# A change to a kernel

A Trainium2 kernel in raw Bass. Each change is traced through the code before it is run; then its result is given, and at the end why.

## The inputs

From the reference program:

~~~python
kernel_name = 'mk_adj_ffn_d1_adj_r2_80bec1'
~~~

The reference program's inputs, by name, type and shape:

~~~text
x: float32 [2048, 512]
adj: float32 [2048, 2048]
L0_gnn_adj_scaling_factor: float32 []
L0_gnn_weight: float32 [512, 512]
L0_gnn_wgt_alpha: float32 []
L0_gnn_act_alpha: float32 []
L0_gnn_act_alpha2: float32 []
L0_ffn_Wr: float32 [512, 16]
L0_ffn_br: float32 [16]
L0_ffn_W1: float32 [16, 512, 512]
L0_ffn_b1: float32 [16, 512]
L0_ffn_g1: float32 [16, 512]
L0_ffn_be1: float32 [16, 512]
L0_ffn_W2: float32 [16, 512, 512]
L0_ffn_b2: float32 [16, 512]
~~~

## The kernel

This version passes the check below. Parts that the changes do not touch are left out, as marked.

~~~python
from contextlib import ExitStack
from itertools import product
import numpy as np
import concourse.bass as bass
from concourse import mybir
ALU = mybir.AluOpType
ACT = mybir.ActivationFunctionType
F32 = mybir.dt.float32
F32R = mybir.dt.float32r
I32 = mybir.dt.int32
AX_X = mybir.AxisListType.X
P = 128
# ... lines 13 to 18 left out
SLOTS = (TOP * N - E) // P + E
# ... lines 20 to 27 left out
ROW = D + E
# ... lines 29 to 97 left out
    before = (np.arange(E)[None, None, :] < mine[:, :, None]) * ~ahead[:, :, None]
# ... lines 99 to 131 left out
def gnn_moe_program(nc, x, adj_steps, gnn_w, scalars, wr, br, w1, b1, g1, be1, w2, b2, consts, xn_rows, bias_dram, out):
    with ExitStack() as ctx:
# ... lines 134 to 216 left out
        e_xg = place("e_xg", [P, ROW], F32)
        e_h_hat = e_xg[:, 0:D]
# ... lines 219 to 225 left out
        xg = place("xg", [P, 2, ROW], F32)
        xg1 = place("xg1", [P, ROW], F32)
# ... lines 228 to 246 left out
        xg0 = place("xg0", [P, ROW], F32)
# ... lines 248 to 253 left out
        def w_part(n, low, e, c):
            at = PART_AT[n][low] * (C * D) + c * D
            return w_split[:, e % 2 * (4 * C * D) + at:e % 2 * (4 * C * D) + at + D] if isinstance(e, int) else \
                w_split[:, bass.ds((e & 1) * (4 * C * D) + at, D)]
        def w_parts(n, low, e, first=0, count=C):
            at = PART_AT[n][low] * (C * D) + first * D
            return w_split[:, e % 2 * (4 * C * D) + at:e % 2 * (4 * C * D) + at + count * D] if isinstance(e, int) else \
# ... lines 261 to 328 left out
        gate_ok = sem("gate_ok")
# ... lines 330 to 332 left out
        gathered = [sem(f"gathered{i}") for i in range(2)]
        first_in = [sem(f"first_in{i}") for i in range(2)]
# ... lines 335 to 363 left out
        e_h_tp = sem("e_h_tp")
# ... lines 365 to 406 left out
        def _(sp):
# ... lines 408 to 485 left out
            sp.wait_ge(gate_ok, 1)
# ... lines 487 to 498 left out
        def _(pool):
# ... lines 500 to 522 left out
            pool.wait_ge(tables_in, 16)
            for h in range(2):
                pool.dma_start(out[N + h * P // 2:N + (h + 1) * P // 2, :], k_sb[h * P // 2:(h + 1) * P // 2, 0:D]
                               ).then_inc(scattered[h], 16)
            for dst, name in ((tri_r, "tri"), (ones_r, "ones"), (ident_r, "ident"), (first_r, "first_rank"),
                              (word_r, "word_of")):
                ins = pool.tensor_copy(dst[:, :], const(name))
            ins.then_inc(rounded, 1)
            def tile_rstd(t):
                pool.wait_ge(mid_ok, t + 1)
                own.link(pool.tensor_scalar(rstd[:, t, 1:2], mv[:, t, 1:2], LN_EPS, None, ALU.add))
                own.link(pool.tensor_tensor(rstd[:, t, 0:1], rstd[:, t, 1:2], neg_half, ALU.pow))
                ins = pool.tensor_scalar(rstd[:, t, 1:2], mv[:, t, 0:1], rstd[:, t, 0:1], -1.0, ALU.mult, ALU.mult)
                ins.then_inc(mid_rstd, 1)
            def last_rstd(t):
                pool.wait_ge(mid_ok, t + 1)
                own.link(pool.tensor_scalar(rstd[:, t, 1:2], mv[:, t, 1:2], LN_EPS, None, ALU.add))
                pool.tensor_tensor(rstd[:, t, 0:1], rstd[:, t, 1:2], neg_half, ALU.pow).then_inc(mid_rstd, 1)
            def dense_gates(b):
                t0, n = GATED[b]
                tiles = slice(t0, t0 + n)
                first, second = (gates[:, 2 + k, tiles].unsqueeze(2).to_broadcast([P, n, E]) for k in range(2))
                if b < 3:
                    pool.wait_ge(gate_parts, b + 1)
                pool.tensor_tensor(scratch[:, tiles, :], mask[:, 1, tiles, :], second, ALU.mult)
                own.link(pool.tensor_tensor(dense[:, tiles, :], mask[:, 0, tiles, :], first, ALU.mult))
                pool.tensor_tensor(dense[:, tiles, :], dense[:, tiles, :], scratch[:, tiles, :], ALU.add).then_inc(dense_ok, 1)
            def last_gates():
                t0, n = GATED[3]
                tiles = slice(t0, t0 + n)
                pool.wait_ge(exp_ok, 5)
                own.link(pool.tensor_scalar(gates[:, 2, tiles], gates[:, 1, tiles], 1.0, None, ALU.add))
                own.link(pool.tensor_tensor(gates[:, 2, tiles], gates[:, 2, tiles], const("minus_one").to_broadcast([P, n]), ALU.pow))
                own.link(pool.tensor_tensor(gates[:, 3, tiles], gates[:, 1, tiles], gates[:, 2, tiles], ALU.mult))
            def row_hits(b, first, last):
                pool.wait_ge(placed_ok, b + 1)
                if not b:
                    pool.wait_ge(split_lo[0], 1)
                if b in (1, 2):
                    pool.wait_ge(table_mm, b)
                if b >= 3:
                    pool.wait_ge(adj_mm, STEPS + WINDOWS + 1)
                for j in range(first, last):
                    ins = pool.tensor_scalar(hit_sets[HIT_SET[b]][1][:, j, :], const("minus_row"),
                                             where_f[:, b % 2, 0, j % 2, j // 2:j // 2 + 1], None, ALU.is_equal)
                if last == (2 if b == 4 else 2 * BATCHES[b][1]):
                    ins.then_inc(rows_hit, 1)
            def early_gather():
                for i in range(2):
                    pool.wait_ge(mid_out[i], 16 * EARLY_TILES)
                pool.wait_ge(gates_out, 32)
                pool.wait_ge(e_tok_ok, 1)
                pool.indirect_dma_start(e_xg[:, :], None, xn_rows[0:EARLY_TILES * P, :],
                                        bass.IndirectOffsetOnAxis(ap=e_tok[:, 0:1], axis=0)).then_inc(e_in, 16)
                pool.indirect_dma_start(xg0[:, :], None, xn_rows[0:EARLY_TILES * P, :],
                                        bass.IndirectOffsetOnAxis(ap=e_tok[:, 1:2], axis=0)).then_inc(first_in[0], 16)
            def early_rstd():
                pool.wait_ge(e_var, 1)
                own.link(pool.tensor_tensor(e_small[:, 9:10], e_small[:, 8:9], neg_half, ALU.pow))
                pool.tensor_scalar(e_small[:, 10:11], e_small[:, 6:7], e_small[:, 9:10], -1.0, ALU.mult, ALU.mult
                                   ).then_inc(e_rstd, 1)
            def early_scatter():
                pool.wait_ge(e_y_ok, 1)
                pool.indirect_dma_start(
                    out, bass.IndirectOffsetOnAxis(ap=e_tok[:, 2:3], axis=0),
                    e_y, None, compute_op=ALU.add).then_inc(e_scattered, 16)
            for t in range(T - 1):
                tile_rstd(t)
                if t in DENSE_BEHIND:
                    dense_gates(DENSE_BEHIND[t])
                if t in ROWS_BEHIND:
                    row_hits(*ROWS_BEHIND[t])
                if t == T - 4:
                    early_gather()
            last_rstd(T - 1)
            row_hits(3, 0, 4)
            early_rstd()
            row_hits(3, 4, 6)
            last_gates()
            pool.wait_ge(picked, 5)
# ... lines 603 to 609 stand in the diff
            for i in range(2):
                pool.wait_ge(mid_out[i], 16 * T)
            pool.wait_ge(gates_out, 16 * len(GATED))
            pool.wait_ge(tok_ok, 1)
            def slot_rstd(s, par):
                pool.wait_ge(h_var, s + 1)
                pool.tensor_tensor(h_rs[:, par, 0:1], h_rs[:, par, 2:3], neg_half, ALU.pow).then_inc(h_rstd, 1)
            gather(1)
# ... lines 618 to 623 stand in the diff
                pool.wait_ge(gate_ok, s + 4)
                gather(s + 5)
            def add_rows(at, par):
                pool.sem_inc(pool_turn, 1)
                pool.indirect_dma_start(
                    out, bass.IndirectOffsetOnAxis(ap=at, axis=0),
                    y_sb[:, par, :], None, compute_op=ALU.add).then_inc(scattered[par], 16)
            def give(s, start):
                pool.wait_ge(scattered[s % 2], s // 2 * 16 + 16)
                pool.wait_ge(scattered[1 - s % 2], start * 16 + (s + 1) // 2 * 16)
# ... lines 634 to 641 stand in the diff
            fetch(1)
            pool.wait_ge(e_scattered, 16)
            give(0, 1)
            def pool_pair(j):
                earlier, word = load_begins(pool, j - 1), load_begins(pool, j)
                for s in (2 * j, 2 * j + 1):
                    slot_rstd(s + 1, (s + 1) % 2)
                    fetch(s)
                    give(s - 1, (word & 1) if s % 2 else (earlier >> 1))
            for j in range(1, SURE + 1):
                pool_pair(j)
            for b in range(BLOCKS):
                with pool.If(rest > SURE + b * 4):
                    for j in range(SURE + b * 4 + 1, SURE + b * 4 + 5):
                        with pool.If(rest > j - 1):
                            pool_pair(j)
            def give_last(back, done, starts):
                par = (3 - back) % 2
                pool.wait_ge(scattered[par], done)
                pool.wait_ge(scattered[1 - par], starts)
                pool.wait_ge(y_ok, rest * 2 + (4 + back))
                add_rows(idx_s[:, back:back + 1], par)
            pool.tensor_copy(idx_s[:, :], scat_i[:, bass.ds(rest * 2 + 1, 3)]).then_inc(idx_ok, 1)
            earlier, word = load_begins(pool, rest), load_begins(pool, rest + 1)
            slot_rstd(rest * 2 + 3, 1)
            pool.wait_ge(idx_ok, 1)
            give_last(0, rest * 16 + 16, (earlier >> 1) * 16 + rest * 16 + 16)
            give_last(1, rest * 16 + 32, (word & 1) * 16 + rest * 16 + 16)
            give_last(2, rest * 16 + 32, (word >> 1) * 16 + rest * 16 + 32)
        @block.scalar
        def _(act):
            def hi_step(par, arrived, before):
                act.wait_ge(adj_in[par], arrived)
                if before is not None:
                    act.wait_ge(adj_mm, before + 1)
                act.activation(adj_hi[:, par, :], adj_raw[:, par, :], ACT.Copy, scale=small[:, 0:1]).then_inc(adj_hi_ok, 1)
            def scale_x(t):
                act.wait_ge(x_rstd, t + 1)
                if t >= 2:
                    act.wait_ge(xq_t, t - 1)
                act.activation(xq[:, t % 2, :], x_sb[:, t, :], ACT.Identity, scale=rstd[:, t, 0:1],
                               bias=rstd[:, t, 1:2]).then_inc(x_scaled, 1)
            def scale_w(c):
                act.activation(gw_raw[:, c * D:(c + 1) * D], gw_raw[:, c * D:(c + 1) * D], ACT.Identity,
                               scale=small[:, 20:21], bias=small[:, 21:22]).then_inc(w_scaled, 1)
            def g_hi(t, par):
                act.wait_ge(xq_t, t + 1)
                act.activation(xq_hi[:, par, :], side_bank(par), ACT.Copy, bias=-MAGIC).then_inc(xq_hi_ok, 1)
            def g_relu(t, par):
                act.wait_ge(sup_mm, t + 1)
                if t >= 2:
                    act.wait_ge(sup_ok, t - 1)
                act.activation(relu_sb[:, par, :], side_bank(2 + par), ACT.Relu, scale=small[:, 5:6]).then_inc(relu_ok, 1)
            def norm_xn(t):
                act.wait_ge(mid_rstd, t + 1)
                if t >= 2:
                    act.wait_ge(xn_tp, t - 1)
                    act.wait_ge(mid_out[t % 2], 32 * (t // 2))
                act.activation(xn[:, t % 2, :], x_sb[:, t, :], ACT.Identity, scale=rstd[:, t, 0:1],
                               bias=rstd[:, t, 1:2]).then_inc(xn_ok, 1)
            def store_xn(t):
                act.dma_start(out[t * P:(t + 1) * P, :], x_sb[:, t, :]).then_inc(mid_out[t % 2], 16)
                if t == T - 1:
                    act.wait_ge(last_xn_ok, 1)
                else:
                    act.wait_ge(xn_ok, t + 1)
                act.dma_start(xn_rows[t * P:(t + 1) * P, 0:D], xn[:, t % 2, :]).then_inc(mid_out[t % 2], 16)
            def finish_t(t):
                act.wait_ge(xn_tp, t + 1)
                act.activation(xn_t[:, t % 2, :], norm_bank(t), ACT.Copy).then_inc(xn_t_ok, 1)
            scale_x(0)
            act.wait_ge(w_rstd, 1)
            scale_w(0)
            scale_x(1)
            g_hi(0, 0)
            scale_w(1)
            scale_w(2)
            scale_w(3)
            g_hi(1, 1)
            scale_x(2)
            scale_x(3)
            for m in range(STEPS):
                for t in (2 * m, 2 * m + 1):
                    g_relu(t, t % 2)
                    if t + 2 < T:
                        g_hi(t + 2, t % 2)
                    if t + 4 < T:
                        scale_x(t + 4)
                    if t == 2 * m:
                        hi_step(m % 2, 16 * (m // 2 + 1), None if m < 2 else m - 1)
            act.wait_ge(tables_in, 16)
            def gate_exp(b):
                t0, n = BATCHES[b]
                act.wait_ge(gate_d, b + 1)
                act.activation(gates[:, 1, t0:t0 + n], gates[:, 0, t0:t0 + n], ACT.Exp).then_inc(exp_ok, 1)
            def early_hi(e, n):
                act.wait_ge(raw_in[n], 32 * (e + 1) + 32 * (e and n))
                if e:
                    for i in range(2):
                        act.wait_ge(mid_out[i], 32 * (2 if n == 0 else 6))
                act.activation(w_parts(n, 0, e), w_raw[:, n, e, :], ACT.Copy).then_inc(split_hi[n], 1)
            def early_x_hi():
                act.wait_ge(e_x_tp, 1)
                act.activation(e_x_hi[:, :], e_x_ps, ACT.Copy).then_inc(e_x_hi_ok, 1)
                act.activation(e_gate[:, :], e_xg[:, D:D + 1], ACT.Copy)
            def early_h_hat():
                act.wait_ge(e_rstd, 1)
                act.activation(e_h_hat, e_h_ps, ACT.Identity, scale=e_small[:, 9:10], bias=e_small[:, 10:11]
                               ).then_inc(e_h_hat_ok, 1)
            def early_seed():
                act.wait_ge(raw_in[1], 64)
                act.wait_ge(acc_read, T)
                act.activation(e_y_ps, bias_rows2[:, 0:D], ACT.Copy).then_inc(e_seeded, 1)
            def early_gelu():
                act.wait_ge(e_h_tp, 1)
                for c in range(C):
                    ins = act.activation(e_g[:, c * P:(c + 1) * P], e_h_t_ps[:, c * P:(c + 1) * P], ACT.Gelu,
                                         scale=g1_sb[:, c:c + 1], bias=be1_sb[:, c:c + 1])
                ins.then_inc(e_gelu_ok, 1)
                act.wait_ge(e_gelu_ok, 1)
                act.activation(e_g_hi[:, :], e_g[:, :], ACT.Copy).then_inc(e_g_hi_ok, 1)
            def early_gated():
                act.wait_ge(e_mm2, 1)
                act.activation(e_y, e_y_ps, ACT.Copy, scale=e_gate[:, 0:1]).then_inc(e_y_ok, 1)
            for w in range(WINDOWS):
                n = STEPS + w
                hi_step(n % 2, 16 * (n // 2 + 1), n - 1)
                if w == 4:
                    finish_t(2)
                for t in range(T):
                    if normed_in(t) == w:
                        norm_xn(t)
                        store_xn(t)
                for t in range(T):
                    if copied_in(t) == w and t != 2:
                        finish_t(t)
                for b in range(3):
                    if w == CHOOSE_IN[b] + 1:
                        gate_exp(b)
                if w in EARLY_HI_IN:
                    early_hi(*EARLY_HI_IN[w])
                if w == EARLY_ROWS_AFTER // 2 + 1:
                    early_x_hi()
            def slot_x_hi(s, par):
# ... lines 786 to 792 stand in the diff
            store_xn(T - 2)
            gate_exp(3)
            finish_t(T - 2)
            act.wait_ge(small_in, 64)
            act.wait_ge(last_xn_ok, 1)
            store_xn(T - 1)
            finish_t(T - 1)
            early_seed()
            early_h_hat()
            slot_x_hi(0, 0)
            slot_gate(0, 0, 1)
            gate_exp(4)
            act.preload_act_table(ACT.Gelu)
            early_gelu()
            act.wait_ge(table_mm, 4)
            act.activation(tab_rows[:, :], table_ps, ACT.Copy).then_inc(tab_rows_ok, 1)
            act.wait_ge(table_mm, len(BATCHES))
            act.activation(tab_sb[:, :, :], table_t_ps, ACT.Copy).then_inc(tab_ok, 1)
            early_hi(1, 1)
            def gated(n, par, landed):
                act.wait_ge(mm2, n + 1)
                act.wait_ge(scattered[par], landed)
                act.activation(y_sb[:, par, :], y_ps(par), ACT.Copy, scale=gate[:, bass.ds(n + 1, 1)]).then_inc(y_ok, 1)
            def split_next(n, e, start):
                with act.If(start == 1):
                    at = bass.ds(((e + 1) & 1) * (C * D), C * D)
                    act.wait_ge(raw_in[n], e * 48 + 96)
                    act.activation(w_parts(n, 0, e + 1), w_raw[:, n, :, :].rearrange("p a n -> p (a n)")[:, at],
                                   ACT.Copy).then_inc(split_hi[n], 1)
            early_gated()
            act.wait_ge(table_ok, 1)
            word = load_plan(act, 0)
            rest = act.value_load(pairs[0:1, 0:1], min_val=E // 2 - 2, max_val=SLOTS // 2 - 2)
            slot_x_hi(1, 1)
            slot_gate(1, 1, expert_in(word, 1))
            def slot_gelu(s, par, e):
                act.wait_ge(h_tp, s + 1)
                for c in range(C):
                    ins = act.activation(g_sb[:, par, c * P:(c + 1) * P], ht_ps(par)[:, c * P:(c + 1) * P],
                                         ACT.Gelu, scale=g1_sb[:, bass.ds(e * C + c, 1)],
                                         bias=be1_sb[:, bass.ds(e * C + c, 1)])
                ins.then_inc(gelu_ok, 1)
                act.wait_ge(gelu_ok, s + 1)
                act.activation(gt_hi[:, par, :], g_sb[:, par, :], ACT.Copy).then_inc(g_hi_ok, 1)
            def slot_seed(s, par, e):
                act.wait_ge(raw_in[1], e * 48 + 48)
                act.wait_ge(y_ok, s + 1)
                act.activation(y_ps(par), bias_rows2[:, bass.ds((e & 3) * D, D)], ACT.Copy).then_inc(y_seeded, 1)
            def slot(s, par, word, landed, last=False):
                e_s, e_a = expert_in(word, par), expert_in(word, par + 2)
                slot_seed(s, par, e_s)
                slot_gelu(s, par, e_s)
                if not last:
                    slot_x_hi(s + 3, 1 - par)
                    slot_gate(s + 3, 1 - par, expert_in(word, par + 3))
                gated(s - 1, 1 - par, landed)
                if not last:
                    split_next(0, e_a, starts_in(word, par + 2))
                split_next(1, e_s, starts_in(word, par))
            act.sem_inc(y_ok, 2)
            act.wait_ge(y_cleared, 2)
            slot_seed(0, 0, expert_in(word, 0))
            slot_gelu(0, 0, expert_in(word, 0))
            slot_x_hi(2, 0)
            slot_gate(2, 0, expert_in(word, 2))
            slot_x_hi(3, 1)
            slot_gate(3, 1, expert_in(word, 3))
            split_next(0, expert_in(word, 2), starts_in(word, 2))
            split_next(1, expert_in(word, 0), starts_in(word, 0))
            slot(1, 1, word, 16)
            def act_pair(j):
                word = load_plan(act, j)
                for par in range(2):
                    slot(j * 2 + par, par, word, j * 16 + 16 * par)
            with act.Fori(1, SURE + 1) as j:
                act_pair(j)
            with act.Fori(0, BLOCKS) as b:
                with act.If(b * 4 < rest - SURE):
                    with act.Fori(0, 4) as i:
                        with act.If(b * 4 + i < rest - SURE):
                            act_pair(b * 4 + i + (SURE + 1))
            word = load_plan(act, rest + 1)
            for par in range(2):
                slot(rest * 2 + (2 + par), par, word, rest * 16 + (16 + 16 * par), last=True)
            gated(rest * 2 + 3, 1, rest * 16 + 32)
            for par in range(2):
                act.wait_ge(gathered[par], rest * 16 + 16 * (3 - par))
            for i in range(2):
                act.wait_ge(scattered[i], rest * 16 + 48)
            act.sem_inc(all_landed, 1)
        @block.vector
        def _(dve):
            own = Chain(dve, dve_own)
            link = own.link
            dve.wait_ge(scalars_in, 16)
            link(dve.reciprocal(small[:, 0:4], sc[:, 0:4]))
            link(dve.tensor_scalar(small[:, 4:5], sc[:, 0:1], sc[:, 3:4], 1.0 / N_ACT, ALU.mult, ALU.mult))
            link(dve.tensor_scalar(small[:, 6:7], sc[:, 2:3], 1.0 / N_ACT, None, ALU.mult))
            link(dve.tensor_scalar(small[:, 7:8], sc[:, 1:2], 1.0 / N_WGT, None, ALU.mult))
            link(dve.tensor_tensor(small[:, 5:6], small[:, 6:7], small[:, 7:8], ALU.mult))
            link(dve.tensor_scalar(small[:, 16:17], small[:, 2:3], N_ACT, None, ALU.mult))
            link(dve.tensor_scalar(small[:, 17:18], small[:, 1:2], N_WGT, None, ALU.mult))
            link(dve.tensor_scalar(small[:, 18:19], small[:, 3:4], N_ACT, None, ALU.mult))
            dve.tensor_scalar(small[:, 20:21], small[:, 1:2], N_WGT, None, ALU.mult)
            link(dve.tensor_scalar(rstd[:, :, 0], small[:, 16:17].to_broadcast([P, T]), 1.0, None, ALU.mult))
            dve.wait_ge(gw_in, 16)
            for c in range(C):
                ins = dve.bn_stats(stats[:, c, :], gw_raw[:, c * D:(c + 1) * D])
            link(ins)
            dve.bn_aggr(small[:, 8:10], stats[:, :, :].rearrange("p a b -> p (a b)")).then_inc(w_means, 1)
            def x_stats(t):
                for i, (t0, n) in enumerate(X_LOADS):
                    if t == t0:
                        dve.wait_ge(x_in[i], 16)
                link(dve.bn_stats(x_st[:, t % 2, :], x_sb[:, t, :]))
                link(dve.bn_aggr(mv[:, t, :], x_st[:, t % 2, :]))
                dve.tensor_scalar(rstd[:, t, 1:2], mv[:, t, 0:1], small[:, 16:17], -1.0, ALU.mult, ALU.mult)
                dve.tensor_scalar(x_pow[:, t:t + 1], mv[:, t, 1:2], LN_EPS, None, ALU.add).then_inc(x_var, 1)
            x_stats(0)
            dve.wait_ge(w_sums, 1)
            link(dve.scalar_tensor_tensor(small[:, 11:12], side_bank(0)[:, 0:1], -1.0 / P, small[:, 8:9], ALU.mult, ALU.add))
            dve.scalar_tensor_tensor(small[:, 15:16], small[:, 11:12], small[:, 11:12], small[:, 9:10], ALU.mult, ALU.add
                                     ).then_inc(w_means, 1)
            dve.tensor_scalar(small[:, 21:22], side_bank(0)[:, 0:1], small[:, 17:18], -1.0 / P, ALU.mult, ALU.mult)
            x_stats(1)
            dve.wait_ge(w_sums, 2)
            dve.tensor_scalar(small[:, 12:13], side_bank(1)[:, 0:1], D * D / (D * D - 1.0) / P, None,
                              ALU.mult).then_inc(w_var, 1)
            def round_w(c):
                at = slice(c * D, (c + 1) * D)
                dve.wait_ge(w_scaled, c + 1)
                link(dve.tensor_scalar(gw_raw[:, at], gw_raw[:, at], N_WGT, -N_WGT, ALU.min, ALU.max))
                dve.tensor_scalar(w_int[:, at], gw_raw[:, at], MAGIC, MAGIC, ALU.add, ALU.subtract).then_inc(w_ready, 1)
            def round_x(t):
                dve.wait_ge(x_scaled, t + 1)
                dve.tensor_scalar(xq[:, t % 2, :], xq[:, t % 2, :], N_ACT, MAGIC, ALU.min, ALU.add).then_inc(xq_ready, 1)
            def x_lo(t, par):
                dve.wait_ge(xq_hi_ok, t + 1)
                dve.scalar_tensor_tensor(xq_lo[:, par, :], side_bank(par), MAGIC, xq_hi[:, par, :].bitcast(F32),
                                         ALU.subtract, ALU.subtract).then_inc(xq_lo_ok, 1)
            def limit_sup(t):
                dve.wait_ge(relu_ok, t + 1)
                return dve.tensor_scalar(relu_sb[:, t % 2, :], relu_sb[:, t % 2, :], small[:, 18:19], N_ACT, ALU.mult, ALU.min)
            def round_sup(t):
                dve.tensor_scalar(sup[:, t, :], relu_sb[:, t % 2, :], MAGIC, MAGIC, ALU.add, ALU.subtract).then_inc(sup_ok, 1)
            def lo_step(par, n):
                dve.wait_ge(adj_hi_ok, n)
                dve.scalar_tensor_tensor(adj_lo[:, par, :], adj_raw[:, par, :], small[:, 0:1], adj_hi[:, par, :].bitcast(F32),
                                         ALU.mult, ALU.subtract).then_inc(adj_lo_ok, 1)
            round_x(0)
            round_w(0)
            round_x(1)
            x_lo(0, 0)
            x_stats(2)
            round_w(1)
            round_w(2)
            round_w(3)
            x_lo(1, 1)
            x_stats(3)
            round_x(2)
            x_stats(4)
            round_x(3)
            x_stats(5)
            for m in range(STEPS):
                for t in (2 * m, 2 * m + 1):
                    limited = own.mark(limit_sup(t))
                    if t + 2 < T:
                        x_lo(t + 2, t % 2)
                    own.need(limited)
                    round_sup(t)
# ... lines 963 to 1229 left out
            rest = dve.value_load(pairs[0:1, 0:1], min_val=E // 2 - 2, max_val=SLOTS // 2 - 2)
# ... lines 1231 to 1255 left out
            with dve.Fori(0, BLOCKS) as b:
                with dve.If(b * 4 < rest - SURE):
                    with dve.Fori(0, 4) as i:
                        with dve.If(b * 4 + i < rest - SURE):
                            dve_pair(b * 4 + i + (SURE + 1))
            slot_g_lo(rest * 2 + 2, 0)
            earlier, word = load_plan(dve, rest), load_plan(dve, rest + 1)
            split_next(1, expert_in(earlier, 1), starts_in(earlier, 1))
            split_next(1, expert_in(word, 0), starts_in(word, 0))
            slot_g_lo(rest * 2 + 3, 1)
            split_next(1, expert_in(word, 1), starts_in(word, 1))
        @block.tensor
        def _(pe):
# ... lines 1269 to 1352 left out
                at = rank_ps[:, 0:n * E]
                first = first_r[:, :].unsqueeze(1).to_broadcast([P, n, E])
                pe.wait_ge(picked, b + 1)
                pe.wait_ge(placed_ok, b)
                pe.matmul(at.rearrange("p (t e) -> p t e", e=E), ones_r[:, :], first, start=True, stop=False)
                pe.matmul(at, tri_r[:, :], chosen[:, t0:t0 + n, :].rearrange("p t e -> p (t e)"), start=False, stop=False)
                ins = pe.matmul(at, ones_r[:, :], so_far[:, t0:t0 + n, :].rearrange("p t e -> p (t e)"), start=False, stop=True)
                if t0 + n in (EARLY_TILES, T):
                    ins = pe.matmul(rank_ps[:, P:P + E], ones_r[:, :], so_far[:, t0 + n, :], start=True, stop=True)
                ins.then_inc(ranks, 1)
            def table(b):
                val, row = hit_sets[HIT_SET[b]]
                pe.wait_ge(hits_ok, b + 1)
                pe.wait_ge(rows_hit, b + 1)
                at = table_ps[:, b // 2 * (E * PAGES):(b // 2 + 1) * (E * PAGES)]
                for j in range(2 * BATCHES[b][1]):
                    ins = pe.matmul(at, row[:, j, :], val[:, j, :], start=b % 2 == 0 and j == 0,
                                    stop=b % 2 == 1 and j == 2 * BATCHES[b][1] - 1)
                ins.then_inc(table_mm, 1)
            def turned_rows():
                pe.wait_ge(tab_rows_ok, 1)
                pe.wait_ge(xn_t_ok, T)
                for h in range(2):
                    for g in range(2):
                        at = (2 * g + h) * P
                        pe.matmul(table_t_ps[:, h, :], tab_rows[:, at:at + P], ident_r[:, :], start=g == 0, stop=False)
            def last_table():
                val, row = hit_sets[HIT_SET[4]]
                n = BATCHES[4][1]
                pe.wait_ge(hits_ok, 5)
                pe.wait_ge(rows_hit, 5)
                pe.wait_ge(last_rows_hit, 1)
                for h in range(2):
                    for j in range(2 * n):
                        ins = pe.matmul(table_t_ps[:, h, :], val[:, j, h * P:(h + 1) * P], row[:, j, :],
                                        start=False, stop=j == 2 * n - 1)
                ins.then_inc(table_mm, 1)
            def early_rows():
                pe.wait_ge(e_in, 16)
                pe.wait_ge(xn_t_ok, T - 3)
                for c in range(C):
                    ins = pe.transpose(e_x_ps[:, c * P:(c + 1) * P], e_xg[:, c * P:(c + 1) * P], ident)
                ins.then_inc(e_x_tp, 1)
            def bias_product(dst, row):
                pe.matmul(dst, two_rows[:, :], bias_row1[:, row], start=True, stop=False)
            def clear_y(par):
                pe.matmul(y_ps(par), ident_r[:, :], tab_rows[:, :], start=True, stop=True).then_inc(y_cleared, 1)
            def early_part(dst, act_part, n, low, last=False):
                for c in range(C):
                    ins = pe.matmul(dst, act_part[:, c * P:(c + 1) * P], w_part(n, low, 0, c),
                                    start=False, stop=last and c == C - 1, skip_group_check=n == 1)
                return ins
            def early_layer_1():
                pe.wait_ge(split_hi[0], 1)
                pe.wait_ge(raw_in[0], 96)
                pe.wait_ge(rows_ok, 1)
                pe.wait_ge(e_x_hi_ok, 1)
                pe.wait_ge(acc_read, T - 1)
                bias_product(e_h_ps, slice(0, D))
                early_part(e_h_ps, e_x_hi, 0, 0)
                pe.wait_ge(split_lo[0], 1)
                early_part(e_h_ps, e_x_hi, 0, 1)
                pe.wait_ge(e_x_lo_ok, 1)
                early_part(e_h_ps, e_x_lo, 0, 0, last=True).then_inc(e_mm1, 1)
            def early_hidden():
                pe.wait_ge(e_h_hat_ok, 1)
                pe.wait_ge(logits_ok, T)
                for c in range(C):
                    ins = pe.transpose(e_h_t_ps[:, c * P:(c + 1) * P], e_h_hat[:, c * P:(c + 1) * P], ident)
                ins.then_inc(e_h_tp, 1)
            def early_layer_2():
                pe.wait_ge(split_hi[1], 1)
                pe.wait_ge(raw_in[1], 64)
                pe.wait_ge(e_g_hi_ok, 1)
                pe.wait_ge(e_seeded, 1)
                early_part(e_y_ps, e_g_hi, 1, 0)
            def early_layer_2_lo():
                pe.wait_ge(split_lo[1], 1)
                early_part(e_y_ps, e_g_hi, 1, 1)
            def early_layer_2_end():
# ... lines 1433 to 1439 stand in the diff
                ins.then_inc(x_tp, 1)
            def first_part(act_part, low, last=False):
                for c in range(C):
                    ins = pe.matmul(h_ps(0), act_part[:, 0, c * P:(c + 1) * P], w_part(0, low, 1, c),
                                    start=False, stop=last and c == C - 1)
                return ins
            def first_layer_1():
                pe.wait_ge(split_hi[0], 2)
                pe.wait_ge(x_hi_ok, 1)
                bias_product(h_ps(0), slice(D, 2 * D))
                first_part(xt_hi, 0)
            def first_layer_1_lo():
                pe.wait_ge(split_lo[0], 2)
                first_part(xt_hi, 1)
            def first_layer_1_end():
                pe.wait_ge(x_lo_ok, 1)
                first_part(xt_lo, 0, last=True).then_inc(mm1, 1)
            pe.wait_ge(tables_in, 16)
            pe.wait_ge(rounded, 1)
            pe.wait_ge(small_in, 64)
            for hs in range(2 * WINDOWS):
                half_step(hs)
                for t in range(T - 2):
                    if routed_after(t) == hs:
                        router(t)
                for t in range(T - 2):
                    if transposed_after(t) == hs:
                        finish_t(t)
                for b in range(3):
                    if RANKS_AFTER[b] == hs:
                        rank(b)
                for b in range(2):
                    if TABLE_AFTER[b] == hs:
                        table(b)
                if hs == EARLY_ROWS_AFTER:
                    early_rows()
            rank(3)
            pe.wait_ge(e_x_lo_ok, 1)
            finish_t(T - 2)
            early_layer_1()
            finish_t(T - 1)
            router(T - 2)
            router(T - 1)
            pe.wait_ge(logits_ok, T - 1)
            rows_t(0, 0, 16)
            table(2)
            early_hidden()
            first_layer_1()
            rank(4)
            first_layer_1_lo()
            table(3)
            early_layer_2()
            turned_rows()
            last_table()
            pe.wait_ge(tab_ok, 1)
            pe.wait_ge(sel_ok, 1)
            pe.wait_ge(xn_t_ok, T)
            for h in range(2):
                ins = pe.matmul(compact_ps, tab_sb[:, h, :], sel[:, h, :].bitcast(F32), start=h == 0, stop=h == 1)
            ins.then_inc(compact_mm, 1)
            first_layer_1_end()
            for kind in range(3):
                for h in range(2):
                    col = 2 * kind + h
                    ins = pe.matmul(words_ps[:, kind * TAB:(kind + 1) * TAB], word_r[:, col:col + 1].to_broadcast([P, P]),
                                    sel[:, h, :], start=h == 0, stop=h == 1)
            ins.then_inc(words_mm, 1)
            early_layer_2_lo()
            early_layer_2_end()
            clear_y(0)
            def layer(dst, n, s, par, e, act_hi, hi_ok, act_lo, lo_ok, done):
                pe.wait_ge(split_hi[n], e + 1)
                if n:
                    pe.wait_ge(y_seeded, s + 1)
                else:
                    bias_product(dst, bass.ds((e & 3) * D, D))
                pe.wait_ge(hi_ok, s + 1)
                for c in range(C):
                    pe.matmul(dst, act_hi[:, par, c * P:(c + 1) * P], w_part(n, 0, e, c), start=False, stop=False,
                              skip_group_check=n == 1)
                pe.wait_ge(lo_ok, s + 1)
                for c in range(C):
                    pe.matmul(dst, act_lo[:, par, c * P:(c + 1) * P], w_part(n, 0, e, c), start=False, stop=False,
                              skip_group_check=n == 1)
                pe.wait_ge(split_lo[n], e + 1)
                for c in range(C):
                    ins = pe.matmul(dst, act_hi[:, par, c * P:(c + 1) * P], w_part(n, 1, e, c), start=False, stop=c == C - 1,
                                    skip_group_check=n == 1)
                ins.then_inc(done, 1)
            def layer_1(s, par, e):
                layer(h_ps(par), 0, s, par, e, xt_hi, x_hi_ok, xt_lo, x_lo_ok, mm1)
            def layer_2(s, par, e):
                layer(y_ps(par), 1, s, par, e, gt_hi, g_hi_ok, gt_lo, g_lo_ok, mm2)
            def hidden_t(s, par):
                if isinstance(s, int) and s == 1:
                    pe.wait_ge(e_y_ok, 1)
                pe.wait_ge(h_hat_ok, s + 1)
                for c in range(C):
                    ins = pe.transpose(ht_ps(par)[:, c * P:(c + 1) * P], h_hat[:, par, c * P:(c + 1) * P], ident)
                ins.then_inc(h_tp, 1)
            def slot(s, par, e_before, e_ahead, landed):
                hidden_t(s, par)
# ... lines 1542 to 1552 stand in the diff
            layer_2(0, 0, expert_in(word, 0))
            rows_t(3, 1, 16)
            layer_1(2, 0, expert_in(word, 2))
            hidden_t(1, 1)
            rows_t(4, 0, 32)
            layer_1(3, 1, expert_in(word, 3))
            def pe_pair(j):
                before = expert_in(load_plan(pe, j - 1), 1)
                word = load_plan(pe, j)
                for par in range(2):
                    slot(j * 2 + par, par, expert_in(word, 0) if par else before, expert_in(word, par + 2),
                         j * 16 + (16 + 16 * par))
            with pe.Fori(1, SURE + 1) as j:
                pe_pair(j)
            with pe.Fori(0, BLOCKS) as b:
                with pe.If(b * 4 < rest - SURE):
                    with pe.Fori(0, 4) as i:
                        with pe.If(b * 4 + i < rest - SURE):
                            pe_pair(b * 4 + i + (SURE + 1))
            hidden_t(rest * 2 + 2, 0)
            before, word = expert_in(load_plan(pe, rest), 1), load_plan(pe, rest + 1)
            layer_2(rest * 2 + 1, 1, before)
            hidden_t(rest * 2 + 3, 1)
            layer_2(rest * 2 + 2, 0, expert_in(word, 0))
            layer_2(rest * 2 + 3, 1, expert_in(word, 1))
_OUT_ROWS = N + P
def kernel(x, adj, L0_gnn_adj_scaling_factor, L0_gnn_weight, L0_gnn_wgt_alpha, L0_gnn_act_alpha, L0_gnn_act_alpha2,
           L0_ffn_Wr, L0_ffn_br, L0_ffn_W1, L0_ffn_b1, L0_ffn_g1, L0_ffn_be1, L0_ffn_W2, L0_ffn_b2):
    import concourse.bacc as bacc
    from concourse.bass_utils import run_bass_kernel_spmd
    def chunked(w):
        w = np.asarray(w)
        w = w.reshape(-1, C, P, w.shape[-1]).transpose(0, 2, 1, 3)
        return np.ascontiguousarray(w.reshape(-1, C * w.shape[-1]))
    def adj_by_step(a):
        a = a.T
        wide = a[:, 0:TQ * P].reshape(STEPS, 2, P, TQ * P).transpose(0, 2, 1, 3).reshape(STEPS * P, 2 * D)
        tall = a[:, TQ * P:].reshape(2, T // 2, P, T - TQ, P).transpose(3, 0, 2, 1, 4).reshape(WINDOWS * P, T // 2 * P)
        return np.ascontiguousarray(np.concatenate([wide, tall], 0))
    def rows(v):
        return np.ascontiguousarray(np.broadcast_to(v, (P, v.size)))
    scalars = np.stack([np.asarray(v).reshape(()) for v in
                        (L0_gnn_adj_scaling_factor, L0_gnn_wgt_alpha, L0_gnn_act_alpha, L0_gnn_act_alpha2)])
    by_hidden = [np.ascontiguousarray(np.asarray(v).reshape(E * C, P).T) for v in (L0_ffn_g1, L0_ffn_be1)]
    ins = {
        "x": np.ascontiguousarray(np.asarray(x).reshape(T, P, D).transpose(1, 0, 2).reshape(P, T * D)),
        "adj_steps": adj_by_step(np.asarray(adj)),
        "gnn_w": chunked(L0_gnn_weight),
        "scalars": rows(scalars),
        "wr": chunked(L0_ffn_Wr),
        "br": rows(np.asarray(L0_ffn_br)),
        "w1": chunked(L0_ffn_W1),
        "b1": np.asarray(L0_ffn_b1),
        "g1": by_hidden[0],
        "be1": by_hidden[1],
        "w2": chunked(L0_ffn_W2),
        "b2": np.repeat(np.asarray(L0_ffn_b2), P, axis=0),
        "consts": constants(),
    }
    nc = bacc.Bacc("TRN2", target_bir_lowering=False, num_devices=1)
    aps = {n: nc.dram_tensor(f"in_{n}", a.shape, mybir.dt.from_np(a.dtype), kind="ExternalInput").ap()
           for n, a in ins.items()}
    xn_rows = nc.dram_tensor("xn_rows", [N, ROW], F32, kind="Internal").ap()
    bias_dram = nc.dram_tensor("bias_dram", [E, 2, D], F32, kind="Internal").ap()
    out = nc.dram_tensor("out", [_OUT_ROWS, D], F32, kind="ExternalOutput").ap()
    gnn_moe_program(nc, xn_rows=xn_rows, bias_dram=bias_dram, out=out, **aps)
    r = run_bass_kernel_spmd(nc, [{f"in_{n}": a for n, a in ins.items()}], core_ids=[0])
    return r.results[0]["out"][:N]
~~~

## The check

Each version is built for the chip and then run in the instruction-level simulator with its race detector on. The run must end, and the outputs must be finite and agree with the reference within bounds. A version can fail by a data race, a semaphore race, a deadlock, NaN or inf, wrong values, a read of memory that it has not written, or a refusal by the build. The simulator fills memory that was never written with NaN and refuses most reads of bytes that still belong to an earlier tile.

## Change 1, to the kernel above

~~~diff
--- before.py
+++ after.py
@@ -603,7 +603,7 @@
             dense_gates(3)
             row_hits(4, 0, 2)
             def gather(s):
-                to, landed = (xg1[:, :], first_in) if s == 1 else (xg[:, s % 2, :], gathered)
+                to, landed = {1: (xg1[:, :], first_in), 4: (e_xg[:, :], gathered)}.get(s, (xg[:, s % 2, :], gathered))
                 return pool.indirect_dma_start(
                     to, None, xn_rows,
                     bass.IndirectOffsetOnAxis(ap=tok_i[:, s:s + 1], axis=0)).then_inc(landed[s % 2], 16)
@@ -618,6 +618,8 @@
             slot_rstd(0, 0)
             gather(2)
             gather(3)
+            pool.wait_ge(e_h_tp, 1)
+            gather(4)
             pool.wait_ge(table_ok, 1)
             rest = pool.value_load(pairs[0:1, 0:1], min_val=E // 2 - 2, max_val=SLOTS // 2 - 2)
             def fetch(s):
@@ -634,8 +636,6 @@
                 pool.wait_ge(y_ok, s + 3)
                 add_rows(scat_i[:, s:s + 1], s % 2)
             early_scatter()
-            pool.wait_ge(gate_ok, 3)
-            gather(4)
             slot_rstd(1, 1)
             fetch(0)
             slot_rstd(2, 0)
@@ -786,7 +786,7 @@
                 act.wait_ge(x_tp, s + 1)
                 act.activation(xt_hi[:, par, :], xt_ps(par), ACT.Copy).then_inc(x_hi_ok, 1)
             def slot_gate(s, par, e):
-                rows = (xg0, xg1)[s] if isinstance(s, int) and s < 2 else xg[:, par, :]
+                rows = {0: xg0, 1: xg1, 4: e_xg}.get(s, xg[:, par, :]) if isinstance(s, int) else xg[:, par, :]
                 act.activation(gate[:, s + 1:s + 2] if isinstance(s, int) else gate[:, bass.ds(s + 1, 1)],
                                rows[:, bass.ds(e + D, 1)], ACT.Copy).then_inc(gate_ok, 1)
             norm_xn(T - 2)
@@ -1433,7 +1433,11 @@
                 pe.wait_ge(e_g_lo_ok, 1)
                 early_part(e_y_ps, e_g_lo, 1, 0, last=True).then_inc(e_mm2, 1)
             def rows_t(s, par, landed):
-                rows, rows_in = ((xg0, xg1)[s], first_in) if isinstance(s, int) and s < 2 else (xg[:, par, :], gathered)
+                rows, rows_in = xg[:, par, :], gathered
+                if isinstance(s, int) and s < 2:
+                    rows, rows_in = (xg0, xg1)[s], first_in
+                if isinstance(s, int) and s == 4:
+                    rows = e_xg
                 pe.wait_ge(rows_in[par], landed)
                 for c in range(C):
                     ins = pe.transpose(xt_ps(par)[:, c * P:(c + 1) * P], rows[:, c * P:(c + 1) * P], ident)
@@ -1542,11 +1546,11 @@
                 rows_t(s + 3, 1 - par, landed)
                 layer_2(s - 1, 1 - par, e_before)
                 layer_1(s + 2, par, e_ahead)
-            rows_t(1, 1, 16)
             pe.wait_ge(table_ok, 1)
             clear_y(1)
             word = load_plan(pe, 0)
             rest = pe.value_load(pairs[0:1, 0:1], min_val=E // 2 - 2, max_val=SLOTS // 2 - 2)
+            rows_t(1, 1, 16)
             hidden_t(0, 0)
             layer_1(1, 1, expert_in(word, 1))
             rows_t(2, 0, 16)
~~~

### Trace

1. Hunks in order.
- Pool, `gather`: slot 4 now lands in `e_xg[:, :]` and counts on `gathered[0]`. Before, it landed in `xg[:, 0, :]`.
- Pool, after `gather(3)`: adds `pool.wait_ge(e_h_tp, 1)` and `gather(4)`.
- Pool, after `early_scatter()`: removes `pool.wait_ge(gate_ok, 3)` and the old `gather(4)`.
- ACT, `slot_gate`: slot 4 reads its gate column from `e_xg`.
- PE, `rows_t`: slot 4 transposes from `e_xg`.
- PE: `rows_t(1, 1, 16)` moves behind `table_ok`, `clear_y(1)` and the loads.

2. New operand. `e_xg` is `[P, ROW]` F32, the same shape as one `xg[:, s % 2, :]` page and as `xg1`. The indirect DMA, the ACT copy and the PE transposes already use such tensors. `rows[:, bass.ds(e + D, 1)]` stays inside ROW = D + E. No space is added, and the operands are legal.

3. Is slot 4 always a Python integer at its readers? On PE the call is `rows_t(4, 0, 32)`. On ACT, `slot(1, 1, word, 16)` calls `slot_gate(s + 3, 1 - par, ...)`, so s is 4 and `isinstance` holds. The Fori loops begin at j = 1, where s + 3 is at least 5, so no dynamic index means slot 4. Both readers use the new home.

4. Are the earlier users of `e_xg` finished? `early_rows` transposes it, then `early_x_hi` waits for `e_x_tp` and copies column D to `e_gate`. Later on the same ACT queue `early_h_hat` overwrites columns 0:D and raises `e_h_hat_ok`. `early_hidden` reads `e_h_hat` and raises `e_h_tp` on its last transpose. The Trainium skill's PSUM page calls the ScalarE queue strict FIFO and says matmuls complete in program order. So `pool.wait_ge(e_h_tp, 1)` comes after all the printed readers and writers. Whether `e_y` or another alias lies over `e_xg` is in the left-out lines 219 to 225.

5. Can the new Pool wait hang? `early_hidden` needs `e_h_hat_ok`, which needs `e_rstd`, which Pool raises in `early_rstd()` beforehand. PE's preceding `rows_t(0, 0, 16)` waits for `first_in[0]`, raised by `early_gather`. `table(2)` needs `rows_hit` 3, also earlier on Pool. No printed edge returns to `gather(2)`, `gather(3)` or later Pool work, so no cycle appears.

6. What did the removed `gate_ok` wait provide? `gate_ok` counts slots in ACT order 0, 1, 2. Reaching 3 means `slot_gate(2, ...)` ran, after `slot_x_hi(2, 0)` had waited for `x_tp` 3, after `rows_t(2, 0, 16)` had waited for `gathered[0]` at 16. The wait thus protected the page `xg[:, 0, :]` and also proved that `gather(2)` had fully counted on `gathered[0]`. The page no longer needs it, but the count remains.

7. Count `gathered[0]` now. Pool issues `gather(2)` with +16 on `gathered[0]`, then `gather(3)` with +16 on `gathered[1]`, then waits for `e_h_tp`, then issues `gather(4)` with +16 on `gathered[0]`. `e_h_tp` depends on the early tile only; it may already be 1 when `gather(2)` is issued. No wait on `gathered[0]` stands between the two. Both DMAs can be in flight together.

8. Follow the consumer. `rows_t(2, 0, 16)` runs `pe.wait_ge(gathered[0], 16)` and then reads `xg[:, 0, :]`. Sixteen can be made of, say, 10 engine increments from `gather(2)` and 6 from `gather(4)`. Does sharing the Pool queue save it? The Trainium skill's DMA page says nothing orders DMAs across the 16 engines, and warns that two in-flight DMAs on one semaphore let a wait pass before the first has landed. So the wait can be met by different increments, and the read of slot 2 rows is not covered. `rows_t(4, 0, 32)` needs both totals and is sound.

9. Other gathers. Slots 0 and 1 use `first_in`, apart from slots 2 and 3. `fetch(0)` waits for `gate_ok` 4 before `gather(5)`, so slot 3 has been consumed. `fetch(1)` waits for 5 before `gather(6)`, so slot 4 has been consumed. Only the pair 2 and 4 overlaps.

10. The moved `rows_t(1, 1, 16)`. ACT's `slot_x_hi(1, 1)` already stands after `act.wait_ge(table_ok, 1)`, and PE's wait for `table_ok` formerly came after these transposes anyway. The increments of `x_tp` keep their slot order. The producer of `table_ok` is left out, so whether it needs `x_tp` 2 cannot be read here; nothing printed makes it do so.

11. Weighing. Step 8 is a structural fault: increments of `gather(4)` are not ordered with PE's wait for 16. It also leaves a possible stale read of `xg[:, 0, :]`, but the ambiguous semaphore is its cause and would be met first. The forecast is a semaphore race on `gathered[0]`.

Verdict before the run: it fails with a semaphore race (chance of passing: 8 in 100).

### Result

The version failed with a semaphore race.

~~~text
SemaphoreRace: PE (I-7107) waits for semaphore $176 gathered0 >= 16, which can be met by Pool (I-668) (incremented it to 16) and also by Pool (I-675) (incremented it to 32): on hardware the wait may pass after either.
~~~

## Trying a fix

Steps 7 and 8 found it: I-7107 is the wait in `rows_t(2, 0, 16)`, I-668 is `gather(2)`, I-675 is `gather(4)`. The repair must order `gather(4)` after the 16 increments of `gather(2)`; a Pool wait there keeps the early issue.

~~~diff
--- before.py
+++ after.py
@@ -620,4 +620,5 @@
             gather(3)
             pool.wait_ge(e_h_tp, 1)
+            pool.wait_ge(gathered[0], 16)
             gather(4)
             pool.wait_ge(table_ok, 1)
~~~

Pool now issues `gather(4)` only after all 16 increments of `gather(2)`, so PE's wait for 16 can count no others. `gather(2)` is already issued and needs nothing later from Pool, so the wait adds no cycle. Totals stay 16 and 32, and no space is added. The remaining risk is a left-out alias of `e_xg`, such as `e_y`, which `gather(4)` could now overwrite before `early_scatter()`; that looks less likely than a pass. Chance of passing: 82 in 100.

The patched version passed the check.

The run passes, which confirms the order that the patch supplies; it was not run on a chip. The patch cures the fault: `gather(4)` is issued after the count that PE waits for. It gives up having `gather(2)` and `gather(4)` in flight together, and keeps the new buffer and the early issue. The forecast guessed at `e_y` in left-out lines; the check found no fault there. No hunk was tested alone. The try says that the repair must order `gather(4)` after the increments of `gather(2)`, which is too strict: an order after PE's wait, as before the change, or a separate semaphore for slot 4 would also remove this race.

## Why change 1 failed

The deciding rule is that an increment which a wait did not count is safe if it is ordered after that wait, or after the increments that the wait counted; the new Pool wait supplies the second. Before the change, `pool.wait_ge(gate_ok, 3)` supplied the first, by way of `slot_gate(2, 0, ...)` and `x_tp`. On a chip, by the Trainium skill's DMA page, mixed engine increments could let PE transpose stale slot 2 rows (not run).

The trace in hindsight. The forecast before the run of the change was right, and by the real cause. Step 8 decided it, resting on the count in step 7; step 6 named the lost protection. One clause of step 7 is false: `e_h_tp` does not depend on the early tile only, for `early_hidden` also waits for `logits_ok` at T and stands behind `rows_t(0, 0, 16)` and `table(2)` on PE; none of these needs `gather(2)`, so the count stands. Recounted, these hold: `gate_ok` 3 does imply `x_tp` 3, `gather(5)` waits for 4 and `gather(6)` for 5, and 10 and 6 make 16. The stale read of `xg[:, 0, :]` that step 11 names follows from the same wait, and the patched version does not have it. Steps 4 and 10 left open whether `e_y` lies over `e_xg` and what produces `table_ok`, both in left-out lines; the patched version keeps the early gather and the moved `rows_t(1, 1, 16)`, and the check found no fault there.

To carry over. When an increment, such as a DMA's, is moved ahead of a wait, check whether that wait also ordered it after a consumer's wait for a lower count of the same semaphore. If it did, order the increment after the consumer's wait or after the increments which that wait counts, or give it another semaphore.
